# A change to a kernel

A Trainium2 kernel in raw Bass. Each change is traced through the code before it is run; then its result is given, and at the end why.

## The inputs

The reference program's inputs, by name, type and shape:

~~~text
x: float32 [32, 56, 128]
ctx_1024: float32 [32, 1500, 128]
mask_BxS2_ik1: int32 [32, 1500]
L0_xattn_Wq: float32 [64, 128]
L0_xattn_bq: float32 [64]
L0_xattn_Wk: float32 [64, 128]
L0_xattn_bk: float32 [64]
L0_ffn_gate_w: float32 [8, 128]
L0_ffn_expert_bias: float32 [8]
L0_ffn_w1: float32 [8, 128, 352]
L0_ffn_w2: float32 [8, 352, 128]
L0_ffn_w3: float32 [8, 128, 352]
L1_xattn_Wq: float32 [128, 128]
L1_xattn_bq: float32 [128]
L1_xattn_Wk: float32 [128, 128]
L1_xattn_bk: float32 [128]
L1_xattn_Wv: float32 [128, 128]
L1_xattn_bv: float32 [128]
L1_xattn_Wo: float32 [128, 128]
L1_xattn_bo: float32 [128]
L1_ffn_gate_w: float32 [8, 128]
L1_ffn_gate_b: float32 [8]
L1_ffn_up_w: float32 [8, 408, 128]
L1_ffn_up_b: float32 [8, 408]
L1_ffn_gp_w: float32 [8, 408, 128]
L1_ffn_gp_b: float32 [8, 408]
L1_ffn_down_w: float32 [8, 128, 408]
L1_ffn_down_b: float32 [8, 128]
L2_xattn_ln_gamma: float32 [128]
L2_xattn_ln_beta: float32 [128]
L2_xattn_w_q: float32 [128, 1024]
L2_xattn_w_kv: float32 [128, 2048]
L2_xattn_w_out: float32 [1024, 128]
L2_xattn_b_out: float32 [128]
L2_xattn_gate: float32 [1]
L2_ffn_w_gate: int32 [384, 128]
L2_ffn_w_up: int32 [384, 128]
L2_ffn_w_down: int32 [128, 384]
L3_xattn_Wq: float32 [128, 128]
L3_xattn_bq: float32 [128]
L3_xattn_Wk: float32 [128, 128]
L3_xattn_bk: float32 [128]
L3_xattn_Wv: float32 [128, 128]
L3_xattn_bv: float32 [128]
L3_xattn_Wo: float32 [128, 128]
L3_xattn_bo: float32 [128]
L3_ffn_gate_w: float32 [8, 128]
L3_ffn_gate_up_proj: float32 [8, 1024, 128]
L3_ffn_down_proj: float32 [8, 128, 512]
~~~

## The kernel

This version passes the check below. Parts that the changes do not touch are left out, as marked.

~~~python
import math
from contextlib import ExitStack, contextmanager
import concourse.bass as bass
from concourse import mybir
F32 = mybir.dt.float32
F16 = mybir.dt.float16
BF16 = mybir.dt.bfloat16
I32 = mybir.dt.int32
U32 = mybir.dt.uint32
ALU = mybir.AluOpType
ACT = mybir.ActivationFunctionType
AX = mybir.AxisListType
D = 128
B, LQ, LK = 32, 56, 1500
T = B * LQ
CH = 448
NCH = T // CH
# ... lines 18 to 20 left out
H = 16
# ... lines 22 to 25 left out
E = 8
# ... lines 27 to 29 left out
def reach(eng, sem, k, per, off):
    if isinstance(k, int):
        if per * k + off > 0:
            eng.wait_ge(sem, per * k + off)
    else:
        assert per + off >= 0
        eng.wait_ge(sem, k * per + off)
# ... lines 37 to 44 left out
class Phases:
    def __init__(self, nc):
        self.nc, self.own, self.before = nc, [], []
        self.own_held, self.before_held = ExitStack(), ExitStack()
    def semaphore(self, name):
        self.own.append(self.own_held.enter_context(self.nc.semaphore(name)))
# ... lines 51 to 60 left out
        self.before, self.before_held = self.own, self.own_held
        self.own, self.own_held = [], ExitStack()
def layer_norm(ph, name, src, dst, ones_mean, psum, affine=None):
    nc = ph.nc
    with ExitStack() as ctx:
        cen = ctx.enter_context(nc.sbuf_tensor(f"{name}_cen", [D, NCH, CH], F32))
        sq = ctx.enter_context(nc.sbuf_tensor(f"{name}_sq", [D, NCH, CH], F32))
        sem = lambda n: ph.semaphore(f"{name}_{n}")
# ... lines 69 to 108 left out
def sigmoid_attention(ph, xT, xnT, ctxT_d, ctx_d, mask_d, wqT_d, bq_d, wk_d, bk_d, ident, psum):
# ... lines 110 to 112 left out
    with ExitStack() as ctx:
        sb = lambda n, s, dt=F32: ctx.enter_context(nc.sbuf_tensor(f"sa_{n}", s, dt))
        sem = lambda n: ph.semaphore(f"sa_{n}")
# ... lines 116 to 119 left out
        qk, bias = [sb(f"qk{i}", [D, LQ]) for i in range(2)], [sb(f"bias{i}", [LQ, 1]) for i in range(2)]
# ... lines 121 to 130 left out
        picked, s_ready, sig_done, sigT_ready, alpha_done, o_ready, y_done, yT_ready, x_done = map(
            sem, ("picked", "s_ready", "sig_done", "sigT_ready", "alpha_done", "o_ready", "y_done", "yT_ready",
                  "x_done"))
        S_BANKS, T_BANKS, O_BANK, Y_BANK = slice(0, 3), slice(3, 6), 6, 7
# ... lines 135 to 145 left out
            def step(k):
                for j, _, last in samples(k):
                    if not (isinstance(k, int) and k == NPAIR - 1):
                        reach(sp, s_ready, k, 2, j + 1)
                        sp.dma_start(ctxT[j][:], ctxT_d[2 * k + j + 2]).then_inc(ctxT_in[j], 16)
                    if not last:
                        reach(sp, o_ready, k, 2, j)
                        sp.dma_start(cx[1 - j][:], ctx_d[2 * k + j + 1]).then_inc(cx_in[1 - j], 16)
# ... lines 154 to 199 left out
            def step(k):
                for j, first, _ in samples(k):
                    if not first:
                        transposes(k, j)
                    scores(k, j)
                    if not (isinstance(k, int) and k == 0):
                        turn(k, j)
                    if not first:
                        output(k, j)
# ... lines 209 to 214 left out
        def _(act):
            for c in range(NCH):
                act.wait_ge(q_ready, c + 1)
                nc.scalar.activation(qT[:, c * CH:(c + 1) * CH], psum[0:DK, c, 0:CH], ACT.Identity,
                                     bias=bq[:]).then_inc(q_done, 1)
# ... lines 220 to 225 left out
            def step(k):
                for j, first, _ in samples(k):
                    reach(act, s_ready, k, 2, j + 1)
                    reach(act, sigT_ready, k, 2, j - 1)
                    nc.scalar.activation(
                        sig[j][0:LQ, :].rearrange("q (a n) -> q a n", a=3), psum[0:LQ, S_BANKS, 0:500],
                        ACT.Sigmoid, bias=bias[j][:], scale=SCALE).then_inc(sig_done, 1)
                    if not first:
                        leave(k, j)
# ... lines 235 to 237 left out
        def _(dve):
# ... lines 239 to 255 left out
            def mask(k, j):
# ... lines 257 to 260 left out
                split = lambda x: x.rearrange("p (a t) q -> p a t q", a=3)
# ... lines 262 to 269 left out
            def step(k):
                for j, first, last in samples(k):
                    if not first:
                        mask(k, j)
                    if not last:
                        reach(dve, s_ready, k, 2, j)
                        reach(dve, sig_done, k, 2, j)
                        pick(*((k, 1) if j == 0 else (k + 1, 0)))
                    if not (isinstance(k, int) and k == 0):
                        add(k, j)
# ... lines 280 to 287 left out
def head_queries(ph, name, xnT, wq_d, bq_d, stack, psum):
    nc = ph.nc
    with ExitStack() as ctx:
        sb = lambda n, s, dt=F32: ctx.enter_context(nc.sbuf_tensor(f"{name}_{n}", s, dt))
        sem = lambda n: ph.semaphore(f"{name}_{n}")
        wq, bq = sb("wq", [D, D]), sb("bq", [D, 1])
        part = [sb("hi", [D, T], F16), sb("lo", [D, T], F16)]
        weights_in, q_ready, hi_done, lo_done, stacked = map(
# ... lines 296 to 315 left out
        def _(act):
            for c in range(NCH):
                act.wait_ge(q_ready, c + 1)
                nc.scalar.activation(part[0][:, c * CH:(c + 1) * CH], psum[:, c, 0:CH], ACT.Identity,
                                     bias=bq[:]).then_inc(hi_done, 1)
# ... lines 321 to 332 left out
def folded_weights(ph, wqT_d, wkT_d, wvT_d, wo_d, gate_d, bo, w_in, w_out, psum):
    DH = 64
    nc = ph.nc
    with ExitStack() as ctx:
        sb = lambda n, s: ctx.enter_context(nc.sbuf_tensor(f"fw_{n}", s, F32))
        sem = lambda n: ph.semaphore(f"fw_{n}")
# ... lines 339 to 376 left out
def folded_queries(ph, xnT, w_in, qx2_d, psum):
    nc = ph.nc
    with ExitStack() as ctx:
        stage = [ctx.enter_context(nc.sbuf_tensor(f"fq_stage{i}", [D, CB, 2, H, LQ], F16)) for i in range(2)]
        sem = lambda n: ph.semaphore(f"fq_{n}")
        ready, hi_done, lo_done = sem("ready"), sem("hi_done"), sem("lo_done")
# ... lines 383 to 418 left out
class Front:
    ITEMS = 6
    def __init__(self, nc, sb, sem, weights, bank, bv_columns):
        self.nc, self.bank, self.weights = nc, bank, weights
        self.wk, self.wv, self.bk, self.bv = sb("wk", [D, D]), sb("wv", [D, D]), sb("bk", [D, 1]), sb("bv", [D, bv_columns])
        self.ctxT = [sb(f"ctxT{i}", [D, LK]) for i in range(2)]
        self.k = [[sb(f"k{n}{i}", [D, LK], F16) for n in ("hi", "lo")] for i in range(2)]
# ... lines 426 to 430 left out
        self.ready, self.hi_done, self.free = sem("side_ready"), sem("khi_done"), sem("side_free")
# ... lines 432 to 445 left out
    def product(self, pe, k, j, i):
        nc = self.nc
        if i == 0:
            pe.wait_ge(self.ctxT_in[j], (k + 1) * 16)
        reach(pe, self.free, k, 2 * self.ITEMS, self.ITEMS * j + i)
        if i < 3:
            nc.tensor.matmul(self.bank[:, 0:500], self.wk[:], self.ctxT[j][:, i * 500:(i + 1) * 500],
                             start=True, stop=True).then_inc(self.ready, 1)
        else:
            for n in range(4):
                t = 4 * (i - 3) + n
                last = nc.tensor.matmul(self.bank[0:KT, n * D:(n + 1) * D],
                                        self.ctxT[j][:, t * KT:(t + 1) * KT], self.wv[:], start=True, stop=True)
            last.then_inc(self.ready, 1)
    def key_hi(self, act, k, j, i):
# ... lines 461 to 463 left out
        self.nc.scalar.activation(self.k[j][0][:, i * 500:(i + 1) * 500], self.bank[:, 0:500], ACT.Identity,
                                  bias=self.bk[:]).then_inc(self.hi_done, 1)
# ... lines 466 to 483 left out
def query_softmax_attention(ph, name, ctxT_d, stack, attnT, proj, scale, ident, own, heads, psum):
    nc = ph.nc
    with ExitStack() as ctx:
        sb = lambda n, s, dt=F32: ctx.enter_context(nc.sbuf_tensor(f"{name}_{n}", s, dt))
        sem = lambda n: ph.semaphore(f"{name}_{n}")
# ... lines 489 to 515 left out
            def step(k):
                end = isinstance(k, int) and k == NPAIR - 1
                for j, first, last in samples(k):
                    if not last:
                        reach(sp, sub_ready, k, 2 * NT, NT * j)
                        front.stack(sp, *after(k, j))
                    if not end:
                        reach(sp, front.ready, k, 12, 6 * j + 6)
                        sp.dma_start(front.ctxT[j][:], ctxT_d[2 * k + j + 2]).then_inc(front.ctxT_in[j], 16)
            over_pairs(sp, step)
        @block.tensor
        def _(pe):
# ... lines 528 to 534 left out
            def subtract(k, s):
# ... lines 536 to 559 left out
            def step(k):
                for j, first, last_sample in samples(k):
                    for t in range(NT):
                        s = NT * j + t
                        if t == 0:
                            front.stacked(pe, k, j)
                            reach(pe, qx_done, k, 2, j + 1)
                        reach(pe, top_done, k, 2 * NT, s)
                        for g in range(TERMS):
                            last = score(psum[0:KT, TOP_BANK + g // 2, :], j, t, g, start=True, stop=True)
                        last.then_inc(s_ready, 1)
                        if not (first and t < 1):
                            subtract(k, s)
                        if not (first and t < LAG):
                            output(k, s)
                        if t in ITEM_AT and not last_sample:
                            front.product(pe, *after(k, j), ITEM_AT[t])
# ... lines 577 to 593 left out
            def step(k):
                for j, first, last_sample in samples(k):
                    for t in range(NT):
                        if not (first and t < 1):
                            exponentials(k, NT * j + t)
                        if t in ITEM_AT and ITEM_AT[t] < 3 and not last_sample:
                            front.key_hi(act, *after(k, j), ITEM_AT[t])
# ... lines 601 to 604 left out
            def step(k):
                for j, _, _ in samples(k):
                    for t in range(NT):
                        s = NT * j + t
                        reach(pool, exp_done, k, 2 * NT, s + 1)
                        pt = p[s % 4]
                        nc.gpsimd.tensor_tensor(f28[s % 2][:], pt[:, :, 0:28], pt[:, :, 28:56],
                                                ALU.add).then_inc(half_done, 1)
                        reach(pool, half_done, k, 2 * NT, s + 1)
                        nc.gpsimd.tensor_tensor(f14[s % 2][:], f28[s % 2][:, :, 0:14], f28[s % 2][:, :, 14:28],
                                                ALU.add).then_inc(quarter_done, 1)
                        reach(pool, quarter_done, k, 2 * NT, s + 1)
                        reach(pool, z_done, k, 2 * NT, s - 1)
                        nc.gpsimd.tensor_tensor(f7[s % 2][:], f14[s % 2][:, :, 0:7], f14[s % 2][:, :, 7:14],
                                                ALU.add).then_inc(tree_done, 1)
            over_pairs(pool, step)
        @block.vector
        def _(dve):
# ... lines 623 to 640 left out
            def attention(k, j):
                reach(dve, o_ready, k, 2 * NT, NT * j)
                reach(dve, attn_done, k, 2, j - 1)
                split = lambda x: x.rearrange("p (a h) q -> p a h q", a=2)
# ... lines 645 to 655 left out
            def step(k):
                for j, first, last_sample in samples(k):
                    for t in range(NT):
                        s = NT * j + t
                        reach(dve, s_ready, k, 2 * NT, s + 1)
                        reach(dve, sub_ready, k, 2 * NT, s - 1)
                        nc.vector.tensor_reduce(
                            ntop[s % 2][:].rearrange("p (a h) -> p a h", a=2),
                            psum[0:KT, TOP_BANK:TOP_BANK + 2, 0:HALF].rearrange("p a (h q) -> p a h q", h=H // 2),
                            AX.X, ALU.max, negate=True).then_inc(top_done, 1)
                        if not (first and t < 3):
                            normalise(k, s)
                        if t == LAG - 1 and not first:
                            attention(k, j)
                        if t == LAG + 1 and not last_sample:
                            queries(*after(k, j))
                        if t in ITEM_AT and not last_sample:
                            item = ITEM_AT[t]
                            (front.key_lo if item < 3 else front.value)(dve, *after(k, j), item)
# ... lines 675 to 678 left out
def row_pieces(r):
    pieces, at = [], 0
# ... lines 681 to 688 left out
def key_softmax_attention(ph, name, ctxT_d, ctx_d, source, dest, proj, scale, ident, ones, masks, psum):
# ... lines 690 to 692 left out
    with ExitStack() as ctx:
        sb = lambda n, s, dt=F32: ctx.enter_context(nc.sbuf_tensor(f"{name}_{n}", s, dt))
        sem = lambda n: ph.semaphore(f"{name}_{n}")
        p = [sb(f"p{i}", [D, LK]) for i in range(2)]
        pT = [[sb(f"pT{n}{i}", [KT, NT, D], F16) for n in ("hi", "lo")] for i in range(2)]
        vs = [[sb(f"v{n}{i}", [KT, NT, D], F16) for n in ("hi", "lo")] for i in range(2)]
# ... lines 699 to 702 left out
        t_ready, hi_done, lo_done = ([sem(f"{n}{i}") for i in range(3)] for n in ("t_ready", "hi_done", "lo_done"))
# ... lines 704 to 709 left out
        T_BANK, O_BANK, SIDE = 3, 6, 7
# ... lines 711 to 723 left out
            cT = [[sb(f"cT{n}{i}", [D, LK], F16) for n in ("hi", "lo")] for i in range(2)]
# ... lines 725 to 744 left out
            def step(k):
                end = isinstance(k, int) and k == NPAIR - 1
                for j, first, last in samples(k):
                    jn = 1 - j
                    if not last:
                        reach(sp, s_ready[2], k, 2 * RT, RT * j)
                        if proj:
                            front.stack(sp, *after(k, j))
                        else:
                            sp.dma_start(qx[jn][:].rearrange("p a n -> p (a n)"),
                                         source[2 * k + j + 1]).then_inc(qx_in[jn], 16)
                    if not end:
                        if proj:
                            reach(sp, front.ready, k, 12, 6 * j + 6)
                            sp.dma_start(front.ctxT[j][:], ctxT_d[2 * k + j + 2]).then_inc(front.ctxT_in[j], 16)
                        else:
                            reach(sp, ctx_lo_done, k, 2, j + 1)
                            sp.dma_start(ctxT[j][:], ctxT_d[2 * k + j + 2]).then_inc(ctxT_in[j], 16)
                            reach(sp, vlo_done, k, 2, j + 1)
                            sp.dma_start(cx[j][:], ctx_d[2 * k + j + 2]).then_inc(v_in[j], 16)
                    if not proj and not first:
                        store(*((k, 0) if j else (k - 1, 1)))
# ... lines 767 to 772 left out
        def _(pool):
            def split_values(k, j, i):
# ... lines 775 to 777 left out
                nc.gpsimd.tensor_tensor(vs[j][0][:, t, :], front.v[j][:, t, :],
                                        ones[0:KT, :].unsqueeze(1).broadcast_to([KT, 4, D]), ALU.mult).then_inc(vhi_done, 1)
                reach(pool, vhi_done, k, 6, 3 * j + i + 1)
                nc.gpsimd.tensor_tensor(vs[j][1][:, t, :], front.v[j][:, t, :], vs[j][0][:, t, :],
                                        ALU.subtract).then_inc(vlo_done, 1)
            def split_context(k, j):
                pool.wait_ge(ctxT_in[j], (k + 1) * 16)
                reach(pool, s_ready[2], k, 2 * RT, RT * (j - 1))
                nc.gpsimd.tensor_tensor(cT[j][0][:], ctxT[j][:], ones[:, 0:1].broadcast_to([D, LK]),
                                        ALU.mult).then_inc(ctx_hi_done, 1)
                reach(pool, ctx_hi_done, k, 2, j + 1)
                nc.gpsimd.tensor_tensor(cT[j][1][:], ctxT[j][:], cT[j][0][:], ALU.subtract).then_inc(ctx_lo_done, 1)
                pool.wait_ge(v_in[j], (k + 1) * 16)
                reach(pool, o_ready, k, 2 * RT, RT * (j - 1))
                nc.gpsimd.tensor_tensor(vs[j][0][:], cx[j][:], ones[0:KT, :].unsqueeze(1).broadcast_to([KT, NT, D]),
                                        ALU.mult).then_inc(vhi_done, 1)
                reach(pool, vhi_done, k, 2, j + 1)
                nc.gpsimd.tensor_tensor(vs[j][1][:], cx[j][:], vs[j][0][:], ALU.subtract).then_inc(vlo_done, 1)
# ... lines 796 to 798 left out
            def step(k):
                for j, _, _ in samples(k):
                    if proj:
                        queries(k, j)
                        for i in range(3):
                            split_values(k, j, i)
                    else:
                        split_context(k, j)
# ... lines 807 to 897 left out
            def step(k):
                for j, first, last_sample in samples(k):
                    for r in range(RT):
                        s = RT * j + r
                        if r == 0:
                            if proj:
                                reach(pe, qx_done, k, 2, j + 1)
                                front.stacked(pe, k, j)
                            else:
                                pe.wait_ge(qx_in[j], (k + 1) * 16)
                                reach(pe, ctx_lo_done, k, 2, j + 1)
                        scores(k, j, r, s)
                        rest(k, j, r, s, not (first and r < 1), not (first and r < 2), not (first and r < 3),
                             not last_sample, proj and not first)
# ... lines 912 to 917 left out
        def _(act):
# ... lines 919 to 924 left out
            def leave(k, s):
# ... lines 926 to 930 left out
                nc.scalar.activation(ox[j][:, r * 128:(r + 1) * 128], psum[:, SIDE, 0:D],
                                     ACT.Copy).then_inc(aT_done, 1)
            def transposed(k, s, i):
# ... lines 934 to 936 left out
                nc.scalar.activation(pT[s % 2][0][:, 4 * i:4 * i + 4, :].rearrange("p t n -> p (t n)"),
                                     psum[0:KT, T_BANK + i, :], ACT.Copy).then_inc(hi_done[i], 1)
            def step(k):
                for j, first, last_sample in samples(k):
                    for r in range(RT):
                        s = RT * j + r
                        if not proj and not (first and r < 4):
                            leave(k, s)
                        behind = not (first and r < 1)
                        if behind:
                            transposed(k, s, 0)
                            transposed(k, s, 1)
                        if r in ITEM_AT and not last_sample:
                            item = ITEM_AT[r]
                            (front.key_hi if item < 3 else front.plain_value)(act, *after(k, j), item)
                        reach(act, shift_done, k, 2 * RT, s + 1)
                        reach(act, t_ready[2], k, 2 * RT, s - 1)
                        for part, (at, to) in enumerate(PARTS):
                            nc.scalar.activation(
                                p[s % 2][:].rearrange("p (a n) -> p a n", a=3)[:, at:to, :], psum[:, at:to, 0:500],
                                ACT.Exp, bias=shift[:, s:s + 1], scale=scale,
                                accum_out=zs[:, s, part:part + 1]).then_inc(exp_done[part], 1)
                        if behind:
                            transposed(k, s, 2)
# ... lines 961 to 968 left out
        def _(dve):
# ... lines 970 to 976 left out
            def transposed(k, s, i):
# ... lines 978 to 981 left out
                nc.vector.tensor_tensor(
                    pT[s % 2][1][:, t, :], psum[0:KT, T_BANK + i, :].rearrange("p (t n) -> p t n", t=4),
                    pT[s % 2][0][:, t, :], ALU.subtract).then_inc(lo_done[i], 1)
# ... lines 985 to 993 left out
            def attention(k, s):
# ... lines 995 to 1004 left out
                if proj:
                    nc.vector.scalar_tensor_tensor(a[s // RT % 2][:, r, c], got, rz[:, n:n + 1], window[:, r, 0:c.stop - c.start],
                                                   ALU.mult, ALU.mult).then_inc(a_done, 1)
                else:
                    nc.vector.tensor_scalar(a[s // RT % 2][:, r, :], got, rz[:, n:n + 1], None, ALU.mult).then_inc(a_done, 1)
# ... lines 1010 to 1013 left out
            def step(k):
                for j, first, last_sample in samples(k):
                    for r in range(RT):
# ... lines 1017 to 1034 left out
                        nc.vector.tensor_scalar(shift[:, c], top[:, c], -scale, LIFT,
                                                ALU.mult, ALU.add).then_inc(shift_done, 1)
# ... lines 1037 to 1056 left out
def output_projection(ph, name, xT, ox_d, w_out, bo, psum):
    nc = ph.nc
    with ExitStack() as ctx:
        ox = [ctx.enter_context(nc.sbuf_tensor(f"{name}_ox{i}", [D, CB, HQ], F32)) for i in range(2)]
        sem = lambda n: ph.semaphore(f"{name}_{n}")
        ox_in = [sem(f"ox_in{i}") for i in range(2)]
        y_ready, x_done = sem("y_ready"), sem("x_done")
        block = ctx.enter_context(ph.block())
        @block.sync
        def _(sp):
            for c in range(NCH):
                if c >= 2:
                    sp.wait_ge(y_ready, c - 1)
                sp.dma_start(ox[c % 2][:], ox_d[c * CB:(c + 1) * CB].rearrange("b p n -> p b n")).then_inc(ox_in[c % 2], 16)
        @block.tensor
        def _(pe):
            for c in range(NCH):
# ... lines 1074 to 1077 left out
                last.then_inc(y_ready, 1)
        @block.vector
        def _(dve):
            for c in range(NCH):
                dve.wait_ge(y_ready, c + 1)
                x = xT[:, c * CH:(c + 1) * CH]
                nc.vector.scalar_tensor_tensor(x, psum[:, c, 0:CH], bo[:], x, ALU.add, ALU.add).then_inc(x_done, 1)
def head_projection(ph, name, xT, attnT, wo_d, bo, psum):
    nc = ph.nc
    with ExitStack() as ctx:
        wo = ctx.enter_context(nc.sbuf_tensor(f"{name}_wo", [D, D], F32))
        wo_in, y_ready, x_done = (ph.semaphore(f"{name}_{n}") for n in ("wo_in", "y_ready", "x_done"))
# ... lines 1090 to 1094 left out
        def _(pe):
            pe.wait_ge(wo_in, 16)
            for c in range(NCH):
                nc.tensor.matmul(psum[:, c, 0:CH], wo[:], attnT[:, c * CH:(c + 1) * CH],
                                 start=True, stop=True).then_inc(y_ready, 1)
        @block.vector
        def _(dve):
            for c in range(NCH):
                dve.wait_ge(y_ready, c + 1)
                x = xT[:, c * CH:(c + 1) * CH]
                nc.vector.scalar_tensor_tensor(x, psum[:, c, 0:CH], bo[:], x, ALU.add, ALU.add).then_inc(x_done, 1)
def router(ph, name, xnT, gate_d, gate_bias_d, select_bias_d, norm_eps, iota, comb, psum):
    nc = ph.nc
    with ExitStack() as ctx:
        sb = lambda n, s, dt=F32: ctx.enter_context(nc.sbuf_tensor(f"{name}_{n}", s, dt))
        sem = lambda n: ph.semaphore(f"{name}_{n}")
        gate, bias = sb("gate", [D, E]), sb("bias", [D, 1, E])
# ... lines 1112 to 1119 left out
        def wide(a):
            return a.unsqueeze(2).broadcast_to([RTOK, NR, E])
        @block.sync
        def _(sp):
            sp.dma_start(gate[:], gate_d).then_inc(weights_in, 16)
            if bias_d is not None:
                sp.dma_start(bias[:, 0, :], bias_d.broadcast_to([D, E])).then_inc(weights_in, 16)
        @block.tensor
        def _(pe):
            pe.wait_ge(weights_in, 32 if bias_d is not None else 16)
# ... lines 1130 to 1138 left out
        def _(dve):
# ... lines 1140 to 1153 left out
            nc.vector.tensor_tensor(logit[:], logit[:], wide(one[:]), ALU.subtract).then_inc(exp_ready, 1)
# ... lines 1155 to 1157 left out
            then(nc.vector.tensor_tensor(prob[:], prob[:], wide(one[:]), ALU.mult))
            key = prob
            if select_bias_d is not None:
# ... lines 1161 to 1169 left out
            wide_iota = iota[0:RTOK, :].unsqueeze(1).broadcast_to([RTOK, NR, E])
            then(nc.vector.tensor_tensor(first[:], wide_iota, wide(indexf[:, :, 0]), ALU.is_equal))
            then(nc.vector.tensor_tensor(second[:], wide_iota, wide(indexf[:, :, 1]), ALU.is_equal))
            then(nc.vector.tensor_tensor(first[:], first[:], second[:], ALU.add))
            then(nc.vector.tensor_tensor(comb[:], first[:], prob[:], ALU.mult))
            if norm_eps is not None:
                then(nc.vector.tensor_reduce(one[:], comb[:], AX.X, ALU.add))
                then(nc.vector.tensor_scalar(one[:], one[:], norm_eps, None, ALU.add))
                then(nc.vector.reciprocal(one[:], one[:]))
                then(nc.vector.tensor_tensor(comb[:], comb[:], wide(one[:]), ALU.mult))
def experts(ph, name, xT, xnT, comb, gate_d, up_d, down_d, biases, pieces, mode, n_exp, ident, ones, psum, int_scale=None):
    NF = len(pieces)
    F = sum(n for _, n in pieces)
    PMAX = max(n for _, n in pieces)
    weighted = mode != "plain"
    NS = 2 if n_exp > 1 else 1
    nc = ph.nc
    with ExitStack() as ctx:
        sb = lambda n, s, dt=F32: ctx.enter_context(nc.sbuf_tensor(f"{name}_{n}", s, dt))
        sem = lambda n: ph.semaphore(f"{name}_{n}")
# ... lines 1190 to 1203 stand in the diff
        if int_scale is not None:
# ... lines 1205 to 1213 stand in the diff
        UNITS = NCH * NS
# ... lines 1215 to 1222 stand in the diff
                sp.dma_start(wg[i][:], gate_d[:, e, :]).then_inc(w_in[i], 16)
                sp.dma_start(wu[i][:], up_d[:, e, :]).then_inc(w_in[i], 16)
                full = [n for _, n in pieces if n == PMAX]
                sp.dma_start(wd[i][:, 0:len(full), :],
                             down_d[e, 0:PMAX * len(full), :].rearrange("(f p) d -> p f d", p=PMAX)).then_inc(w_in[i], 16)
                if len(full) < NF:
                    at, n = pieces[-1]
                    sp.dma_start(wd[i][0:n, NF - 1, :], down_d[e, at:at + n, :]).then_inc(w_in[i], 16)
                if mode == "bias":
                    gb_d, ub_d, db_d = biases
                    sp.dma_start(gb[i][:], gb_d[e]).then_inc(w_in[i], 16)
                    sp.dma_start(ub[i][:], ub_d[e]).then_inc(w_in[i], 16)
                    sp.dma_start(db[i][:], db_d[e]).then_inc(w_in[i], 16)
            if int_scale is not None:
                sp.dma_start(raw[0][:], gate_d[:, 0, :]).then_inc(w_in[0], 16)
# ... lines 1238 to 1246 stand in the diff
        def _(pe):
            def weights(k, i):
                reach(pe, diag_done, k, NS, i + 1)
                for c in range(NCH):
                    reach(pe, wide_done, k, UNITS, NCH * i + c)
                    nc.tensor.matmul(psum[:, W_BANK, 0:CH], ones[0:RTOK, :],
                                     diag[i][:, 4 * c:4 * c + 4, :].rearrange("p i n -> p (i n)"),
                                     start=True, stop=True).then_inc(wide_ready, 1)
            def down(k, u, f):
# ... lines 1256 to 1266 stand in the diff
                if weighted:
                    weights(k, 0)
# ... lines 1269 to 1291 stand in the diff
            for f in range(NF):
                down(max(n_exp // 2, 1), 0, f)
        @block.scalar
        def _(act):
            def weights(k, i):
# ... lines 1297 to 1307 stand in the diff
                for u in range(UNITS):
                    i = u // NCH
                    if weighted and NS == 2 and u == 2:
                        weights(k, 1)
                    for f, (at, n) in enumerate(pieces):
                        m = NF * u + f
                        if mode == "bias":
                            reach(act, g_ready, k, UNITS * NF, m + 1)
                            if u % NCH == 0 and f == 0:
                                act.wait_ge(w_in[i], (k + 1) * 16 * loads)
                            reach(act, mid_done, k, UNITS * NF, m - 1)
                            nc.scalar.activation(act_out[m % 2][0:n, :], psum[0:n, G_BANK + m % 2, 0:CH],
                                                 ACT.Identity, bias=gb[i][0:n, f:f + 1]).then_inc(act_done, 1)
                            reach(act, mid_done, k, UNITS * NF, m + 1)
                            reach(act, y_ready, k, UNITS, u - 1)
                            nc.scalar.activation(hid[u % 2][0:n, f, :], prod[m % 2][0:n, :],
                                                 ACT.Silu).then_inc(h_done, 1)
                        else:
                            reach(act, g_ready, k, UNITS * NF, m + 1)
# ... lines 1327 to 1345 stand in the diff
                c = comb[:, :, e:e + 1] if isinstance(k, int) else comb[:, :, bass.ds(e, 1)]
                nc.vector.tensor_tensor(diag[i][:], ident[0:RTOK, 0:RTOK].unsqueeze(1).broadcast_to([RTOK, NR, RTOK]),
                                        c.broadcast_to([RTOK, NR, RTOK]), ALU.mult).then_inc(diag_done, 1)
# ... lines 1349 to 1355 stand in the diff
                reach(dve, y_ready, k, UNITS, u + 1)
                reach(dve, x_done, k, UNITS, u - 1)
                out, got = y[u % 2][:], psum[:, Y_BANK + u % 2, 0:CH]
                if mode in ("in", "plain"):
                    nc.vector.tensor_copy(out, got).then_inc(y_done, 1)
                else:
                    if c == 0:
                        reach(dve, wide_done, k, UNITS, NCH * (u // NCH + 1))
                    w = wide[i][:, c * CH:(c + 1) * CH]
                    if mode == "bias":
# ... lines 1366 to 1371 stand in the diff
                    nc.vector.tensor_scalar(dst[:], src[:], int_scale, None, ALU.mult).then_inc(w_cast, 1)
            def step(k):
                if weighted:
                    diagonals(k, 0)
                    if mode == "in":
                        inputs(k, 0)
                for u in range(UNITS):
                    i = u // NCH
                    if weighted and NS == 2 and u == 1:
                        diagonals(k, 1)
                    if mode == "in" and u == 3:
                        inputs(k, 1)
                    for f, (at, n) in enumerate(pieces):
                        m = NF * u + f
                        reach(dve, act_done, k, UNITS * NF, m + 1)
                        reach(dve, u_ready, k, UNITS * NF, m + 1)
                        up = psum[0:n, U_BANK + m % 2, 0:CH]
                        if mode == "bias":
                            if u % NCH == 0 and f == 0:
                                dve.wait_ge(w_in[i], (k + 1) * 16 * loads)
                            reach(dve, h_done, k, UNITS * NF, m - 1)
                            nc.vector.scalar_tensor_tensor(prod[m % 2][0:n, :], up, ub[i][0:n, f:f + 1],
# ... lines 1394 to 1405 stand in the diff
        sb = lambda n, s, dt=F32: ctx.enter_context(nc.sbuf_tensor(n, s, dt))
        xT, xnT = sb("xT", [D, T]), sb("xnT", [D, T])
        ident, ones, ones_mean = sb("ident", [D, D]), sb("ones", [D, D]), sb("ones_mean", [D, D])
        heads, own, iota = sb("heads", [D, H]), sb("own", [D, GH]), sb("iota", [D, E])
        window, same_query = sb("window", [D, RT, 32]), sb("same_query", [D, RT, LQ])
        gamma, beta, bo = sb("gamma", [D, 1]), sb("beta", [D, 1]), [sb(f"bo{i}", [D, 1]) for i in range(3)]
        comb = sb("comb", [RTOK, NR, E])
        psum = ctx.enter_context(nc.psum_tensor("psum", [D, 8, 512], F32))
        qx2_d = nc.dram_tensor("qx2_scratch", (B, D, 2 * HQ), F16, kind="Internal").ap()
        ox_d = nc.dram_tensor("ox_scratch", (B, D, HQ), F32, kind="Internal").ap()
        ph = Phases(nc)
        start_in, const_done = ph.semaphore("start_in"), ph.semaphore("const_done")
        col = lambda n: a[n].rearrange("(d o) -> d o", o=1)
        row = lambda n: a[n].rearrange("(o d) -> o d", o=1)
        with ph.block() as block:
            @block.sync
            def _(sp):
                moves = [(xT[:], a["xT"]), (ident[:], a["ident"]), (heads[:], a["heads"]),
# ... lines 1424 to 1426 left out
                for dst, src in moves:
                    sp.dma_start(dst, src).then_inc(start_in, 16)
                sp.wait_ge(start_in, 16 * len(moves))
            @block.vector
            def _(dve):
                nc.vector.memset(ones[:], 1.0).then_inc(const_done, 1)
                nc.vector.memset(ones_mean[:], 1.0 / D).then_inc(const_done, 1)
        norm = lambda name: layer_norm(ph, name, xT, xnT, ones_mean, psum)
        norm("n0")
        sigmoid_attention(ph, xT, xnT, a["ctxT"], a["ctx"].rearrange("b (t p) d -> b p t d", p=KT),
# ... lines 1437 to 1439 left out
        router(ph, "r0", xnT, a["L0_ffn_gate_wT"], None, row("L0_ffn_expert_bias"), None, iota, comb, psum)
        experts(ph, "e0", xT, xnT, comb, a["L0_ffn_w1"], a["L0_ffn_w3"], a["L0_ffn_w2"], None,
                [(0, 128), (128, 128), (256, 96)], "in", E, ident, ones, psum)
        norm("n2")
        with nc.sbuf_tensor("attnT1", [D, T], F32) as attnT:
            with nc.sbuf_tensor("stack1", [D, TERMS, T], F16) as stack:
# ... lines 1446 to 1458 left out
        with nc.sbuf_tensor("w_out2", [D, H, D], F32) as w_out:
            with nc.sbuf_tensor("w_in2", [D, H, D], F32) as w_in:
# ... lines 1461 to 1470 left out
        with nc.sbuf_tensor("attnT3", [D, T], F32) as attnT:
            with nc.sbuf_tensor("stack3", [D, TERMS, T], F16) as stack:
# ... lines 1473 to 1535 left out
~~~

## The check

Each version is built for the chip and then run in the instruction-level simulator with its race detector on. The run must end, and the outputs must be finite and agree with the reference within bounds. A version can fail by a data race, a semaphore race, a deadlock, NaN or inf, wrong values, a read of memory that it has not written, or a refusal by the build. The simulator fills memory that was never written with NaN and refuses most reads of bytes that still belong to an earlier tile.

## Change 1, to the kernel above

~~~diff
--- before.py
+++ after.py
@@ -1190,14 +1190,26 @@
         wg = [sb(f"wg{i}", [D, F]) for i in range(NS)]
         wu = [sb(f"wu{i}", [D, F]) for i in range(NS)]
         wd = [sb(f"wd{i}", [PMAX, NF, D]) for i in range(NS)]
-        hid = [sb(f"hid{i}", [PMAX, NF, CH]) for i in range(2)]
+        wgs, wus = ([[sb(f"{n}{i}{x}", [D, F], F16) for x in ("hi", "lo")] for i in range(NS)] for n in ("wg", "wu"))
+        splits = [(wg, wgs), (wu, wus)]
+        if mode == "bias":
+            hid = [sb(f"hid{i}", [PMAX, NF, CH]) for i in range(2)]
+        else:
+            wds = [[sb(f"wd{i}{x}", [PMAX, NF, D], F16) for x in ("hi", "lo")] for i in range(NS)]
+            splits.append((wd, wds))
+            hid = [sb(f"hid{i}", [PMAX, CH]) for i in range(4)]
+            hids = [[sb(f"hid{i}{x}", [PMAX, NF, CH], F16) for x in ("hi", "lo")] for i in range(2)]
+        NSP = 2 * len(splits)
+        PAIRS = ((0, 0), (0, 1), (1, 0))
         act_out = [sb(f"act_out{i}", [PMAX, CH]) for i in range(2)]
         prod = [sb(f"prod{i}", [PMAX, CH]) for i in range(2)]
         y = [sb(f"y{i}", [D, CH]) for i in range(2)]
         if weighted:
             diag = [sb(f"diag{i}", [RTOK, NR, RTOK]) for i in range(2)]
             wide = [sb(f"wide{i}", [D, T]) for i in range(2)]
-        xs = [sb(f"xs{i}", [D, T]) for i in range(2)] if mode == "in" else None
+        NX = NS if mode == "in" else 1
+        xs = sb("xs", [D, T]) if mode == "in" else xnT
+        xss = [[sb(f"xs{i}{x}", [D, T], F16) for x in ("hi", "lo")] for i in range(NX)]
         if mode == "bias":
             gb, ub = ([sb(f"{n}{i}", [PMAX, NF]) for i in range(2)] for n in ("gb", "ub"))
             db = [sb(f"db{i}", [D, 1]) for i in range(2)]
@@ -1205,9 +1217,9 @@
             raw = [sb(f"raw{i}", [D, F], I32) for i in range(2)] + [sb("raw2", [PMAX, NF, D], I32)]
         loads = (2 + (1 if all(n == PMAX for _, n in pieces) else 2)) + (3 if mode == "bias" else 0)
         w_in = [sem(f"w_in{i}") for i in range(NS)]
-        (w_cast, diag_done, wide_ready, wide_done, xs_done, g_ready, u_ready, act_done, mid_done, h_done,
+        (w_cast, w_clear, w_split, hi_done, lo_done, diag_done, wide_ready, wide_done, xs_done, g_ready, u_ready, act_done, mid_done, h_done,
          y_ready, y_done, x_done) = map(sem, (
-             "w_cast", "diag_done", "wide_ready", "wide_done", "xs_done", "g_ready", "u_ready", "act_done",
+             "w_cast", "w_clear", "w_split", "hi_done", "lo_done", "diag_done", "wide_ready", "wide_done", "xs_done", "g_ready", "u_ready", "act_done",
              "mid_done", "h_done", "y_ready", "y_done", "x_done"))
         G_BANK, U_BANK, Y_BANK, W_BANK = 0, 2, 4, 6
         block = ctx.enter_context(ph.block())
@@ -1215,8 +1227,9 @@
         def over(eng, step):
             step(0)
             if n_exp > 2:
-                with eng.Fori(1, n_exp // 2) as k:
+                with eng.Fori(1, n_exp // 2 - 1) as k:
                     step(k)
+                step(n_exp // 2 - 1)
         @block.sync
         def _(sp):
             def load(e, i):
@@ -1238,9 +1251,12 @@
                 sp.dma_start(raw[1][:], up_d[:, 0, :]).then_inc(w_in[0], 16)
                 sp.dma_start(raw[2][:], down_d[0].rearrange("(f p) d -> p f d", p=PMAX)).then_inc(w_in[0], 16)
             else:
+                sp.wait_ge(w_clear, NS)
                 def step(k):
                     for i in range(NS):
-                        reach(sp, x_done, k, UNITS, NCH * (i - 1))
+                        if mode == "bias":
+                            reach(sp, x_done, k, UNITS, NCH * (i - 1))
+                        reach(sp, w_split, k, NS * NSP, NSP * (i - 1))
                         load(NS * k + i, i)
                 over(sp, step)
         @block.tensor
@@ -1256,11 +1272,19 @@
                 u -= 1
                 i = u // NCH % NS
                 n = pieces[f][1]
-                reach(pe, h_done if mode == "bias" else mid_done, k, UNITS * NF, NF * u + f + 1)
+                reach(pe, h_done if mode == "bias" else lo_done, k, UNITS * NF, NF * u + f + 1)
                 if f == 0:
                     reach(pe, y_done, k, UNITS, u - 1)
-                last = nc.tensor.matmul(psum[:, Y_BANK + u % 2, 0:CH], wd[i][0:n, f, :], hid[u % 2][0:n, f, :],
-                                        start=f == 0, stop=f == NF - 1)
+                out = psum[:, Y_BANK + u % 2, 0:CH]
+                if mode == "bias":
+                    last = nc.tensor.matmul(out, wd[i][0:n, f, :], hid[u % 2][0:n, f, :],
+                                            start=f == 0, stop=f == NF - 1)
+                else:
+                    if f == 0 and u % NCH == 0:
+                        reach(pe, w_split, k, NS * NSP, NSP * i + 6)
+                    for x, (a, b) in enumerate(PAIRS):
+                        last = nc.tensor.matmul(out, wds[i][a][0:n, f, :], hids[u % 2][b][0:n, f, :],
+                                                start=f == 0 and x == 0, stop=f == NF - 1 and x == 2)
                 if f == NF - 1:
                     last.then_inc(y_ready, 1)
             def step(k):
@@ -1269,23 +1293,27 @@
                 for u in range(UNITS):
                     i, c = u // NCH, u % NCH
                     if c == 0:
-                        if int_scale is not None:
-                            pe.wait_ge(w_cast, 3)
-                        else:
+                        if mode == "bias":
                             pe.wait_ge(w_in[i], (k + 1) * 16 * loads)
+                        reach(pe, w_split, k, NS * NSP, NSP * i + 4)
                         if mode == "in":
-                            reach(pe, xs_done, k, NS, i + 1)
+                            reach(pe, xs_done, k, 3 * NS, 3 * (i + 1))
+                        elif isinstance(k, int) and k == 0:
+                            pe.wait_ge(xs_done, 2)
                     if weighted and NS == 2 and u == 2:
                         weights(k, 1)
-                    src = xs[i] if mode == "in" else xnT
+                    src = xss[i % NX]
+                    def product(bank, w):
+                        for x, (a, b) in enumerate(PAIRS):
+                            last = nc.tensor.matmul(psum[0:n, bank + m % 2, 0:CH], w[i][a][:, at:at + n],
+                                                    src[b][:, c * CH:(c + 1) * CH], start=x == 0, stop=x == 2)
+                        return last
                     for f, (at, n) in enumerate(pieces):
                         m = NF * u + f
                         reach(pe, act_done, k, UNITS * NF, m - 1)
-                        nc.tensor.matmul(psum[0:n, G_BANK + m % 2, 0:CH], wg[i][:, at:at + n],
-                                         src[:, c * CH:(c + 1) * CH], start=True, stop=True).then_inc(g_ready, 1)
+                        product(G_BANK, wgs).then_inc(g_ready, 1)
                         reach(pe, mid_done, k, UNITS * NF, m - 1)
-                        nc.tensor.matmul(psum[0:n, U_BANK + m % 2, 0:CH], wu[i][:, at:at + n],
-                                         src[:, c * CH:(c + 1) * CH], start=True, stop=True).then_inc(u_ready, 1)
+                        product(U_BANK, wus).then_inc(u_ready, 1)
                         if not (isinstance(k, int) and k == 0 and u == 0):
                             down(k, u, f)
             over(pe, step)
@@ -1297,11 +1325,17 @@
                 for c in range(NCH):
                     reach(act, wide_ready, k, UNITS, NCH * i + c + 1)
                     if mode == "in":
-                        reach(act, xs_done, k, NS, i - 1)
+                        reach(act, xs_done, k, 3 * NS, 3 * (i - 1))
                     else:
                         reach(act, y_done, k, UNITS, NCH * (i - 1))
                     nc.scalar.activation(wide[i][:, c * CH:(c + 1) * CH], psum[:, W_BANK, 0:CH],
                                          ACT.Copy).then_inc(wide_done, 1)
+            def hidden_hi(k, m):
+                m -= 1
+                u, f, n = m // NF, m % NF, pieces[m % NF][1]
+                reach(act, mid_done, k, UNITS * NF, m + 1)
+                reach(act, y_ready, k, UNITS, u - 1)
+                nc.scalar.activation(hids[u % 2][0][0:n, f, :], hid[m % 4][0:n, :], ACT.Copy).then_inc(hi_done, 1)
             def step(k):
                 if weighted:
                     weights(k, 0)
@@ -1327,19 +1361,48 @@
                             reach(act, mid_done, k, UNITS * NF, m - 1)
                             nc.scalar.activation(act_out[m % 2][0:n, :], psum[0:n, G_BANK + m % 2, 0:CH],
                                                  ACT.Silu).then_inc(act_done, 1)
+                            if not (isinstance(k, int) and k == 0 and m == 0):
+                                hidden_hi(k, m)
             over(act, step)
+            if mode != "bias":
+                hidden_hi(max(n_exp // 2, 1), 0)
         @block.gpsimd
         def _(pool):
-            def step(k):
+            def split(k, i, n):
+                if n == 0:
+                    if int_scale is not None:
+                        pool.wait_ge(w_cast, 3)
+                    else:
+                        pool.wait_ge(w_in[i], (k + 1) * 16 * loads)
+                    reach(pool, y_ready, k, UNITS, NCH * (i - 1))
+                whole, pair = splits[n][0][i][:], splits[n][1][i]
+                if n == 2:
+                    whole = whole.rearrange("p f d -> p (f d)")
+                    pair = [x[:].rearrange("p f d -> p (f d)") for x in pair]
+                else:
+                    pair = [x[:] for x in pair]
+                nc.gpsimd.tensor_tensor(pair[0], whole, ones[0:whole.shape[0], 0:1].broadcast_to(whole.shape),
+                                        ALU.mult).then_inc(w_split, 1)
+                reach(pool, w_split, k, NS * NSP, NSP * i + 2 * n + 1)
+                nc.gpsimd.tensor_tensor(pair[1], whole, pair[0], ALU.subtract).then_inc(w_split, 1)
+            for n in range(len(splits)):
+                split(0, 0, n)
+            def step(k):
+                last = isinstance(k, int) and k == max(n_exp // 2, 1) - 1
                 for u in range(UNITS):
                     c = u % NCH
                     reach(pool, y_done, k, UNITS, u + 1)
                     reach(pool, x_done, k, UNITS, u)
                     x = xT[:, c * CH:(c + 1) * CH]
                     nc.gpsimd.tensor_tensor(x, x, y[u % 2][:], ALU.add).then_inc(x_done, 1)
+                    if NS == 2 and c < len(splits) and not (last and u >= NCH):
+                        split(k if u < NCH else k + 1, 1 - u // NCH, c)
             over(pool, step)
         @block.vector
         def _(dve):
+            if int_scale is None:
+                for i in range(NS):
+                    nc.vector.memset(wd[i][:, NF - 1, :], 0.0).then_inc(w_clear, 1)
             def diagonals(k, i):
                 reach(dve, wide_ready, k, UNITS, NCH * (i - 1))
                 e = NS * k + i
@@ -1349,7 +1412,13 @@
             def inputs(k, i):
                 reach(dve, wide_done, k, UNITS, NCH * (i + 1))
                 reach(dve, u_ready, k, UNITS * NF, NCH * NF * (i - 1))
-                nc.vector.tensor_tensor(xs[i][:], xnT[:], wide[i][:], ALU.mult).then_inc(xs_done, 1)
+                nc.vector.tensor_tensor(xs[:], xnT[:], wide[i][:], ALU.mult).then_inc(xs_done, 1)
+                pair(k, i, 3 * NS, 3 * i + 1)
+            def pair(k, i, per, at):
+                reach(dve, xs_done, k, per, at)
+                nc.vector.tensor_copy(xss[i][0][:], xs[:]).then_inc(xs_done, 1)
+                reach(dve, xs_done, k, per, at + 1)
+                nc.vector.tensor_tensor(xss[i][1][:], xs[:], xss[i][0][:], ALU.subtract).then_inc(xs_done, 1)
             def outputs(k, u):
                 u -= 1
                 i, c = u // NCH % NS, u % NCH
@@ -1366,6 +1435,14 @@
                         nc.vector.scalar_tensor_tensor(out, got, db[i][:], w, ALU.add, ALU.mult).then_inc(y_done, 1)
                     else:
                         nc.vector.tensor_tensor(out, got, w, ALU.mult).then_inc(y_done, 1)
+            def hidden_lo(k, m):
+                m -= 1
+                u, f, n = m // NF, m % NF, pieces[m % NF][1]
+                reach(dve, hi_done, k, UNITS * NF, m + 1)
+                nc.vector.tensor_tensor(hids[u % 2][1][0:n, f, :], hid[m % 4][0:n, :], hids[u % 2][0][0:n, f, :],
+                                        ALU.subtract).then_inc(lo_done, 1)
+            if mode != "in":
+                pair(0, 0, 0, 0)
             if int_scale is not None:
                 dve.wait_ge(w_in[0], 48)
                 for dst, src in ((wg[0], raw[0]), (wu[0], raw[1]), (wd[0], raw[2])):
@@ -1394,12 +1471,17 @@
                                                            act_out[m % 2][0:n, :], ALU.add,
                                                            ALU.mult).then_inc(mid_done, 1)
                         else:
-                            reach(dve, y_ready, k, UNITS, u - 1)
-                            nc.vector.tensor_tensor(hid[u % 2][0:n, f, :], act_out[m % 2][0:n, :], up,
+                            reach(dve, hi_done, k, UNITS * NF, m - 3)
+                            reach(dve, lo_done, k, UNITS * NF, m - 3)
+                            nc.vector.tensor_tensor(hid[m % 4][0:n, :], act_out[m % 2][0:n, :], up,
                                                     ALU.mult).then_inc(mid_done, 1)
+                            if not (isinstance(k, int) and k == 0 and m == 0):
+                                hidden_lo(k, m)
                     if not (isinstance(k, int) and k == 0 and u == 0):
                         outputs(k, u)
             over(dve, step)
+            if mode != "bias":
+                hidden_lo(max(n_exp // 2, 1), 0)
             outputs(max(n_exp // 2, 1), 0)
 def build(nc, a, out):
     with ExitStack() as ctx:
~~~

### Trace

1. Hunks, in order.
   - Allocation adds fp16 pairs `wgs`, `wus`, `wds`, `hids` and `xss`. `hid` becomes four `[PMAX, CH]` slots outside bias mode, and `xs` becomes one buffer or `xnT`.
   - Semaphores `w_clear`, `w_split`, `hi_done` and `lo_done` are added.
   - `over` peels the last trip.
   - SP waits on `w_clear` and `w_split`.
   - PE issues three fp16 products per tile.
   - ACT gains `hidden_hi`, Pool gains `split`, and DVE gains memsets, `pair` and `hidden_lo`.

2. Space in "in" mode (F=352, NF=3), per partition:
   - wg+wu 5632, wd 3072, wgs+wus 5632, wds 3072
   - hid 7168, hids 10752, act_out+prod+y 10752
   - diag 14336, wide 14336, xs 7168, xss 14336

   The sum is 96256 bytes. Outer tensors add about 19 KiB, far below roughly 208 KiB. The sizes for bias and plain calls are in lines left out. There the growth is the pairs only.

3. `over`. With n_exp=8 it runs `step(0)`, k=1 and 2 in `Fori(1, 3)`, then `step(3)`. The tails use `max(n_exp // 2, 1)` = 4, as before. With n_exp=1 only `step(0)` runs. A zero-trip loop would need n_exp=4. The "in" call passes E=8, and the bias call is in lines left out.

4. `w_split` numbering. NSP=6 and NS=2 give 12 increments per pair of experts.
   - Before the loop Pool does slot 0, reaching 1..6.
   - In step k, u=0..2 does slot 1 of k (12k+7..12k+12).
   - u=4..6 does slot 0 of k+1 (12k+13..12k+18). In step 3 `last and u >= NCH` stops this.

   Inside `split`, the wait for the low part is `NSP * i + 2 * n + 1`. For k=1, i=1, n=2 that is 12+6+5=23, exactly the high write just issued. This wait matters because the Trainium skill, on the GPSIMD engine, warns that consecutive Pool instructions are no barrier between cores. Here each read has it.

5. Can SP reload `wg[i]` while Pool reads it? SP waits 12k+6(i-1). For k=1, i=0 that is 6, slot 0 fully split; for i=1 it is 12, slot 1 split. Pool waits `(k + 1) * 16 * loads`, all the DMAs of that trip. The next trip's DMAs cannot be issued before that split ends, so no foreign increment can meet the wait. In bias mode PE also reads fp32 `wd[i]`, and ACT and DVE read the biases. SP keeps the `x_done` wait there, and PE keeps its `w_in` wait.

6. Is there an unwritten read in the last piece? `wd` rows 96..127 at f=2 are never loaded, but `split` reads all 128. The line `nc.vector.memset(wd[i][:, NF - 1, :], 0.0).then_inc(w_clear, 1)` fills them, and `sp.wait_ge(w_clear, NS)` orders the DMAs behind it. The later DMAs touch rows 0..95 only, so the zeros stay. With `int_scale` the printed `raw[2]` load covers every row, the cast covers all of `wd[0]`, and Pool waits `w_cast` 3.

7. Can Pool overwrite `wgs`/`wds` under PE? The wait is `reach(pool, y_ready, k, UNITS, NCH * (i - 1))`. For (k=1, i=0) it is 4, units 0..3 of trip 0 through down. For i=1 it is 8. The gate and up products of those units precede their downs, and the skill's TensorE page says matmuls start and complete in program order. Closed for n=1 and n=2 too, since they follow on Pool's queue.

8. PE reads. Products wait for 12k+6i+4, both wg and wu pairs. `down` waits for 12k+6i+6 when its decremented u is 0 or 4. With u=-1, i = -1 % 2 = 1 and u % NCH = 3, so it adds no wait; the wait made at unit 4 of the trip before covers it. `product` reads `n, at, m, src` at call time inside the f loop, so the bindings are current.

9. Could Pool, PE and SP form a cycle? PE at unit 4 needs two slot-1 splits, placed after `y_done` of units 0 and 1. DVE gives unit 1 at the end of its u=2. The down of unit 4 runs in PE's unit 5 and needs the third split, after `y_done` of unit 2, given at DVE's u=3. Trip k+1 needs the splits at Pool u=4 and 5, then u=6, whose outputs DVE gives at u=5, 6 and 7. In bias mode SP's `x_done` 8k+4 for the next slot 0 is reached by Pool's u=3, before the split at u=4. No cycle there.

10. `xs` and `xss`. `xs_done` counts six per trip. `inputs(k,0)` makes 6k+1, `pair` waits 6k+1 and then 6k+2, and PE waits 6k+3. `inputs(k,1)` goes to 6k+6, and PE waits that. `xss[i]` reuse waits `u_ready` 24k+12(i-1), all of the old slot's products. Single `xs`: may `inputs(0,1)` overwrite it during the low-part read? DVE has by then waited `u_ready` 9 at u=2, and PE sent those only after `xs_done` 3, the low part's own increment. The same holds across trips through PE's wait at unit 4. Outside "in", `pair(0, 0, 0, 0)` makes 2 and PE waits 2. ACT's wait before reusing `wide[i]` is 6k+3(i-1), past the multiply that read it.

11. Hidden ring. DVE writes `hid[m % 4]` after `hi_done` and `lo_done` m-3, so both readers of m-4 are done. At m=0 of k=1 the offset -3 gives 21; item 20 used slot 0, and 20's increments make 21. The lagged item m=-1 gives u=-1, f=2, slot 3; item 23 had slot 3 and `hids[1]`. Right names.

12. `hids` reuse. ACT waits `y_ready` u-1, unit u-2 consumed. DVE's low write has no such wait. Its `hi_done` m+1 wait follows ACT's `y_ready` wait for the same item, so PE's read is ordered through ACT. PE waits `lo_done`, which implies the high part. DVE's old read of the high part is ordered before ACT's new write through `lo_done`, PE and `y_ready`.

13. ACT/DVE/PE cycle? ACT at m issues silu m, then needs `mid_done` m, the item before. DVE at m needs silu m, then `hi_done` m, which ACT gives right after silu m. PE after product m needs `lo_done` m-2, given by DVE at item m-2. At a trip's start DVE's `inputs` needs `wide_done`, and ACT runs `weights(k, 0)` before silu 0, independent of item 23. The tails `hidden_hi`, `hidden_lo`, `down` and `outputs` match: for n_exp=8 `lo_done` must reach 96, and 4*24 items are made.

14. PSUM and operands. Each gate or up group opens on x=0 in its own bank. The Y group opens once at f=0, x=0, while other groups use other banks, so its bits stay. N=448 fits a bank, and both matmul operands are fp16. Pool touches SBUF only. The DVE inputs all start at partition 0. Three-term hi/lo products leave out only lo·lo, about 2^-22 relative, so the fp32-like result stays close. Values beyond fp16 range would break it, but nothing printed suggests them.

15. Weighing. No step ended in a fault. The riskiest new access is DVE's low write to `hids[u % 2][1]`, closed by `reach(act, y_ready, k, UNITS, u - 1)` in `hidden_hi` together with `reach(dve, hi_done, k, UNITS * NF, m + 1)`. What remains uncertain is the sizes and calls of the experts other than the "in" call, which are not printed. The forecast is a pass.

Verdict before the run: it passes the check (chance of passing: 84 in 100).

### Result

The version passed the check.

## Why change 1 passed

A near version failed with a data race:

~~~text
RaceCondition: Single-core race (core 0)
WRITE(e0_hid0) without proper synchronization with prior op READ(e0_hid0) which is DVE instruction #225, but this WRITE is only synchronized with DVE instructions through #223.
Prior Instruction I-2905 : DVE TensorTensor wait:S[e0_hi_done]>=1 out=[dt.float16@e0_hid0lo_set:[[1344, 128], [1, 448]]] in=[dt.float32@e0_hid0_set:[[448, 128], [1, 448]], dt.float16@e0_hid0hi_set:[[1344, 128], [1, 448]]] op=AluOpType.subtract  update:S[e0_lo_done]++1
[cut]
~~~

From that version to this one:

~~~diff
--- before.py
+++ after.py
@@ -1198,5 +1198,5 @@
             wds = [[sb(f"wd{i}{x}", [PMAX, NF, D], F16) for x in ("hi", "lo")] for i in range(NS)]
             splits.append((wd, wds))
-            hid = [sb(f"hid{i}", [PMAX, CH]) for i in range(2)]
+            hid = [sb(f"hid{i}", [PMAX, CH]) for i in range(4)]
             hids = [[sb(f"hid{i}{x}", [PMAX, NF, CH], F16) for x in ("hi", "lo")] for i in range(2)]
         NSP = 2 * len(splits)
@@ -1336,5 +1336,5 @@
                 reach(act, mid_done, k, UNITS * NF, m + 1)
                 reach(act, y_ready, k, UNITS, u - 1)
-                nc.scalar.activation(hids[u % 2][0][0:n, f, :], hid[m % 2][0:n, :], ACT.Copy).then_inc(hi_done, 1)
+                nc.scalar.activation(hids[u % 2][0][0:n, f, :], hid[m % 4][0:n, :], ACT.Copy).then_inc(hi_done, 1)
             def step(k):
                 if weighted:
@@ -1440,5 +1440,5 @@
                 u, f, n = m // NF, m % NF, pieces[m % NF][1]
                 reach(dve, hi_done, k, UNITS * NF, m + 1)
-                nc.vector.tensor_tensor(hids[u % 2][1][0:n, f, :], hid[m % 2][0:n, :], hids[u % 2][0][0:n, f, :],
+                nc.vector.tensor_tensor(hids[u % 2][1][0:n, f, :], hid[m % 4][0:n, :], hids[u % 2][0][0:n, f, :],
                                         ALU.subtract).then_inc(lo_done, 1)
             if mode != "in":
@@ -1472,6 +1472,7 @@
                                                            ALU.mult).then_inc(mid_done, 1)
                         else:
-                            reach(dve, hi_done, k, UNITS * NF, m - 1)
-                            nc.vector.tensor_tensor(hid[m % 2][0:n, :], act_out[m % 2][0:n, :], up,
+                            reach(dve, hi_done, k, UNITS * NF, m - 3)
+                            reach(dve, lo_done, k, UNITS * NF, m - 3)
+                            nc.vector.tensor_tensor(hid[m % 4][0:n, :], act_out[m % 2][0:n, :], up,
                                                     ALU.mult).then_inc(mid_done, 1)
                             if not (isinstance(k, int) and k == 0 and m == 0):
~~~

The easiest place to break is the `hid` ring. ACT and DVE both read each slot, and DVE later rewrites it.

In the near version there were two slots. The write at item m waited for `hi_done` m-1, so ACT's reads through item m-2 were done. DVE's own low-part read of item m-2 had been issued just before, in step m-1, and nothing waited for it.

The message names that pair. I-2905 waits `S[e0_hi_done]>=1`, so it is item 0, reading `e0_hid0`. The later write to `e0_hid0` (item 2, by the code) is ordered only "through #223", while the read is #225. The rule is the message's: issue order on DVE does not count as synchronization.

The passing version has four slots, `reach(dve, hi_done, k, UNITS * NF, m - 3)` and `reach(dve, lo_done, k, UNITS * NF, m - 3)`. Item m reuses the slot of m-4, and m-3 increments cover items up to m-4, so both readers are complete. At k=1, m=0 the count is 21, and item 20 held slot 0. The wider ring also keeps the `lo_done` wait away from the read just issued. Whether the near version's overlap would corrupt data on a chip is not run; the skill's measured case is a read after a write.

The trace in hindsight. The forecast was right. Step 11 decided it: "both readers of m-4 are done" is exactly what the near version lacked for m-2. Step 15 ranked the `hids` low write as riskiest, whereas the near run broke in `hid`; step 11 had still closed that slot. Recounted and holding: 96256 bytes, `w_split` 23, `xs_done` six per trip, `lo_done` 96. Step 4 gives a wrong reason for a sound wait. The skill's warning is about a read of partitions that a different core wrote, while here the high write and the low read cover the same partitions from partition 0, so each core reads what it wrote itself. The wait is still what puts a semaphore between the two instructions. Step 14's "leave out only lo·lo" is also short: each low part is itself rounded to fp16, which loses a residue of similar size. No ordering or count in the other steps is false. The space total and call arguments of the bias and plain experts (steps 2, 3) rested on left-out lines; the pass settles them for this build. The absence of large values in step 14 was an assumption, settled only for the test's inputs.

To carry over. When a ring slot gains a second reader on the engine that also rewrites it, check that the waits or an explicit drain before the rewrite cover the completion of each reader, directly or through another engine, the engine's own read included, and that the ring depth matches the count waited for.
